# A change to a kernel

A Trainium2 kernel in raw Bass. Each change is traced through the code before it is run; then its result is given, and at the end why.

## The inputs

From the reference program:

~~~python
kernel_name = 'mk_hybrid_d1_jaxref_r4_600c7b'
~~~

The reference program's inputs, by name, type and shape:

~~~text
L0_attn_a_x: float32 [8, 512, 256]
L0_attn_a_wq: float32 [256, 256]
L0_attn_a_wk: float32 [256, 256]
L0_attn_a_wv: float32 [256, 256]
L0_attn_a_wo: float32 [256, 256]
L0_attn_a_w1: float32 [256, 704]
L0_attn_a_w2: float32 [704, 256]
L0_attn_a_w3: float32 [256, 704]
L0_attn_a_ln1_g: float32 [256]
L0_attn_a_ln1_b: float32 [256]
L0_attn_a_ln2_g: float32 [256]
L0_attn_a_ln2_b: float32 [256]
L0_attn_b_w_q: float32 [256, 256]
L0_attn_b_w_k: float32 [256, 256]
L0_attn_b_w_v: float32 [256, 256]
L0_attn_b_w_o: float32 [256, 256]
L0_ffn_gate_w: float32 [8, 256]
L0_ffn_fc1_w: float32 [8, 1024, 256]
L0_ffn_fc1_b: float32 [8, 1, 1024]
L0_ffn_fc2_w: float32 [8, 1024, 256]
L0_ffn_fc2_b: float32 [8, 1, 256]
~~~

## The kernel

This version passes the check below. Parts that the changes do not touch are left out, as marked.

~~~python
from contextlib import ExitStack
import numpy as np
import concourse.bass as bass
from concourse import mybir
ALU = mybir.AluOpType
ACT = mybir.ActivationFunctionType
AX = mybir.AxisListType
F32 = mybir.dt.float32
BF16 = mybir.dt.bfloat16
U32 = mybir.dt.uint32
F32R = mybir.dt.float32r
P = 128
NSEQ, SEQ, D = 8, 512, 256
NTOK = NSEQ * SEQ
NT = NTOK // P
TPS = SEQ // P
KD = D // P
# ... lines 18 to 21 left out
HID, HIDP = 704, 768
KH = HIDP // P
NE, TOPK, EH = 8, 2, 1024
CAP = TOPK * ((NTOK + NE - 1) // NE)
# ... lines 26 to 32 stand in the diff
SROWS = NPROD * HD
class Program:
    def __init__(self, nc, ctx):
        self.nc, self.ctx, self.prefix, self.sems = nc, ctx, "", []
    def sem(self, name):
        self.sems.append(self.nc.alloc_semaphore(name=self.prefix + name))
        return self.sems[-1]
# ... lines 40 to 43 left out
    def sb(self, name, shape, dt=F32, ctx=None):
        return (ctx or self.ctx).enter_context(self.nc.sbuf_tensor(self.prefix + name, shape, dt))
class Chain:
    def __init__(self, eng, sem, per=0, it=None, start=0):
        self.eng, self.sem, self.base, self.k, self.per = eng, sem, start, 0, per
        self.it = it
    def value(self):
        n = self.base + self.k
        return n if self.it is None else self.it * self.per + n
    def __call__(self, ins):
        ins.then_inc(self.sem, 1)
        self.k += 1
        self.eng.wait_ge(self.sem, self.value())
# ... lines 57 to 60 left out
        self.it, self.per, self.base, self.k = it, per, 0, base
def rstd_steps(link, dve, act_sqrt, stat, mean, rstd, tmp, sq_done):
    me, mo = stat[:, :, 1], stat[:, :, 4]
# ... lines 64 to 67 left out
    link(dve.tensor_tensor(tmp[:, 1, :], stat[:, :, 2], stat[:, :, 5], ALU.add))
    link(dve.tensor_scalar(tmp[:, 1, :], tmp[:, 1, :], 1.0 / D, EPS, ALU.mult, ALU.add))
# ... lines 70 to 73 left out
    link(dve.tensor_tensor(tmp[:, 0, :], rstd[:, :], rstd[:, :], ALU.mult))
    link(dve.tensor_tensor(tmp[:, 0, :], tmp[:, 0, :], tmp[:, 1, :], ALU.mult))
    link(dve.tensor_scalar(tmp[:, 0, :], tmp[:, 0, :], -0.5, 1.5, ALU.mult, ALU.add))
    link(dve.tensor_tensor(rstd[:, :], rstd[:, :], tmp[:, 0, :], ALU.mult))
# ... lines 78 to 84 stand in the diff
    chain, var_ready, sqrt_ready = pr.sem("chain"), pr.sem("var_ready"), pr.sem("sqrt_ready")
    rows_ready = pr.sem("rows_ready")
    rounds = [(src, stats)] + ([(normalised, stat_of_normalised)] if normalised is not None else [])
    with nc.Block() as block:
        @block.sync
# ... lines 90 to 97 stand in the diff
                act.wait_ge(var_ready, n + 1)
                act.activation(st["tmp"][:, 2, :], st["tmp"][:, 1, :], ACT.Sqrt).then_inc(sqrt_ready, 1)
        @block.vector
        def _(dve):
# ... lines 102 to 111 stand in the diff
                def sqrt_back(n=n):
                    dve.wait_ge(sqrt_ready, n + 1)
                rstd_steps(link, dve, to_sqrt, st["stat"], st["mean"], st["rstd"], st["tmp"], sqrt_back)
                if n + 1 < len(rounds):
                    with dve.Fori(0, NSEQ) as b:
                        for i in range(TPS):
                            t = b * TPS + i
                            last = dve.tensor_scalar(normalised[:, bass.ds(t, 1), :], rows[:, bass.ds(t, 1), :],
                                                     st["mean"][:, bass.ds(t, 1)], st["rstd"][:, bass.ds(t, 1)],
                                                     ALU.subtract, ALU.mult)
                        last.then_inc(rows_ready, 1)
                    dve.wait_ge(rows_ready, NSEQ * (2 * n + 2))
    pr.prefix = layer_prefix
def attention_plan(windowed):
    NJ = 8 if windowed else 4
    rounds = 4 if windowed else 8
    per_group = rounds // 4
    units = 8 if windowed else 16
    weight = {"Z": 0, "S": 4 if windowed else 2, "O": 5, "O1": 5, "H": 2, "T": 2, "J1": 4, "J": 4, "V1": 4, "V": 4}
    project = [(k, n, 1) for n in range(2) for k in ("V1", "V")] + [("T", 0, 2), ("T", 1, 2)] \
        + [(k, j, 2) for j in range(NJ) for k in ("J1", "J")]
    others = [("Z", 0, 2)]
    for r in range(rounds):
        for s in range(4):
# ... lines 136 to 140 left out
            for _ in range(3 if windowed else 1):
                if project and 4 * r + s >= (4 if windowed and project[0][2] == 2 else 1):
                    others.append(project.pop(0))
        if r:
            others.append(("O", r - 1, 0))
    others += [("O1", rounds - 1, 0)] + ([("H", 2, 0)] if windowed else []) + [("O", rounds - 1, 0), ("H", 3, 0)]
    assert not project
    maxima = []
    for i in range(TPS):
        for m in range(units):
            maxima.append(("M", i * units + m, 1))
            if i and m == units // 2:
                maxima.append(("N", i - 1, 1))
    begin = BEGIN[windowed]
    total = sum(weight[k] for k, _, _ in others) - begin
    plan, done, taken = [], -begin, 0
    for unit in others:
        plan.append(unit)
        done += weight[unit[0]]
        want = len(maxima) * max(0, done) // total
# ... lines 161 to 167 stand in the diff
    UPT = 8 if windowed else 16
    MU = TPS * UPT + TPS
    RND = 4 if windowed else 8
    RPG = RND // 4
    SU = 4 * RND
    NJ = 8 if windowed else 4
# ... lines 174 to 181 stand in the diff
    links = lambda plan: sum(LINKS.get(k, 0) + 4 * (k == "M" and n % UPT == UPT - 1) for k, n, _ in plan)
    def first(it, c):
        return type(it) is int and it == 0 and c == 0
    def order(eng, unit, link=None):
        per = x_units(step_plan)
        def steps(plan, it, c, x, looped=False):
# ... lines 188 to 191 left out
        x0 = x = x_units(ahead_of_all)
        if link:
            link.start(None, 0, 0)
        steps(ahead_of_all, 0, 0, 0)
        with eng.Fori(0, NSEQ // 2 - 1) as it:
            if link:
                link.start(it, 2 * links(step_plan), links(ahead_of_all))
            for c in range(2):
                x = steps(step_plan, it, c, x, looped=True)
            if link:
                assert link.k == links(ahead_of_all) + link.per, (link.k, link.per)
        it = NSEQ // 2 - 1
        x = x0 + per * (NSEQ - 2)
        if link:
            link.start(None, 0, links(ahead_of_all) + links(step_plan) * (NSEQ - 2))
        x = steps(only(0, 1), it, 0, x)
        steps(only(0), it, 1, x)
    with ExitStack() as ctx:
        sb = lambda n, s, d=F32: pr.sb(n, s, d, ctx)
# ... lines 211 to 219 stand in the diff
        v_ones = sb("v_ones", [P, 2, TPS, NH, 2 * HD])
        probs = sb("probs", [P, 2, 4, 2 * SEQ])
        row_max = sb("row_max", [P, TPS, NH])
        neg_max = sb("neg_max", [P, 2, NH])
        neg_parts = sb("neg_parts", [P, TPS, 3, NH], BF16)
        maxT = sb("maxT", [3 * NH, SEQ], BF16)
        headsT = sb("headsT", [P, 2, SEQ])
        recip = sb("recip", [P, TPS, 4])
# ... lines 228 to 237 stand in the diff
                                                 pr.sem("z_turned"))
        x_done, x_free = pr.sem("bank7_done"), pr.sem("bank7_read")
        zT_ready, v_ready = pr.sem("zT_ready"), pr.sem("v_ready")
# ... lines 241 to 247 left out
        scoresT_done, probs_ready, values_done = pr.sem("scoresT_done"), pr.sem("probs_ready"), pr.sem("values_done")
        headsT_ready, cat_turned, catT_ready = pr.sem("headsT_ready"), pr.sem("cat_turned"), pr.sem("catT_ready")
        out_done, out_added = pr.sem("out_done"), pr.sem("out_added")
# ... lines 251 to 268 stand in the diff
                                          ].rearrange("c p t -> p c t"), parts[:, g]).then_inc(parts_out[g], 16)
                def load_half(half, it, c):
                    s = c % 2
                    heads_ = slice(half * NH // 2, (half + 1) * NH // 2)
                    for qk in range(2):
                        sp.wait_ge(parts_out[qk * KD + half], (it * 2 + c) * 16 + 16)
                    for qk in range(2):
                        stack = (q_stack, k_stack)[qk]
                        for n in range(NPROD):
                            part = (Q_PARTS, K_PARTS)[qk][n]
                            sp.dma_start(stack[n * HD:(n + 1) * HD, s, heads_],
                                         qk_parts[s, qk, part, half * P:(half + 1) * P].rearrange("(h d) t -> d h t", d=HD)
                                         ).then_inc(stack_in[s][half], 16)
                def step(it, c, project=True):
                    sp.wait_ge(scoresT_done, (it * 2 + c) * SU + 1)
                    load_half(1, it, c + 1)
                    if project:
                        for half in range(KD):
                            sp.wait_ge(stack_in[c % 2][half], (it + c // 2) * LOADS + LOADS)
                        for g in range(NPJ):
                            store_parts(g, it, c + 2)
                        sp.wait_ge(scoresT_done, (it * 2 + c) * SU + SU // 2 + 1)
# ... lines 291 to 296 left out
                    store_parts(g, 0, 1)
                load_half(0, 0, 1)
                with sp.Fori(0, NSEQ // 2 - 1) as it:
# ... lines 300 to 305 stand in the diff
                pool.wait_ge(setup_done, 1)
                pool.memset(k_stack[SROWS:SROWS + 32, :, :, :], 1.0).then_inc(setup_done, 1)
                pool.wait_ge(setup_done, 2)
                if windowed:
                    pool.wait_ge(weights_in, 16 * NW)
                def scale_rows(b):
                    if not windowed:
                        return
                    pool.wait_ge(z_normed, b + 1)
                    for i in range(TPS):
                        ins = pool.tensor_tensor(z[:, i, :], z[:, i, :], gain[:, 0, :], ALU.mult)
                    ins.then_inc(z_scaled, 1)
                    pool.wait_ge(z_scaled, b + 1)
                    for i in range(TPS):
                        ins = pool.tensor_tensor(z[:, i, :], z[:, i, :], gain[:, 1, :], ALU.add)
                    ins.then_inc(z_ready, 1)
                def load_max(it, c):
                    pool.wait_ge(max_done, (it * 2 + c) * MU + MU)
                    pool.sem_inc(passed, 1)
                    for k in range(3):
                        pool.dma_start(q_stack[SROWS + k:SROWS + k + 1, c % 2],
                                       maxT[k * NH:(k + 1) * NH, :]).then_inc(max_in[c % 2], 16)
                scale_rows(0)
                scale_rows(1)
                load_max(0, 0)
                with pool.Fori(0, NSEQ // 2 - 1) as it:
                    for c in range(2):
                        scale_rows(it * 2 + c + 2)
                        load_max(it, c + 1)
                load_max(NSEQ // 2 - 1, 1)
            @block.scalar
            def _(act):
                def unit(kind, n, it, c, x):
                    b = it * 2 + c
                    if kind == "T":
                        act.wait_ge(x_done, x + 1)
                        act.activation(zT[:, n, :], psum[:, 7, :], ACT.Copy).then_inc(x_free, 1)
                    elif kind == "V":
                        act.wait_ge(x_done, x + 1)
                        act.activation(v_ones[:, c % 2, 2 * n:2 * n + 2, :, 0:HD],
                                       psum[:, 7, :].rearrange("p (i h d) -> p i h d", i=2, h=NH),
                                       ACT.Copy).then_inc(x_free, 1)
                    elif kind == "S":
                        r, s = n // 4, n % 4
                        act.wait_ge(scoresT_done, b * SU + n + 2)
                        if r >= 2:
                            act.wait_ge(values_done, b * RND + r - 1)
                        act.activation(probs[:, r % 2, s, :],
                                       psum[:, 2 + 2 * (n % 2):4 + 2 * (n % 2), :].rearrange("p a c -> p (a c)"),
                                       ACT.Exp, scale=SCALE).then_inc(probs_ready, 1)
                    elif kind == "O" and n % RPG == RPG - 1:
                        act.wait_ge(values_done, b * RND + n + 1)
                        act.activation(headsT[:, n // RPG % 2, :], psum[:, 6, :], ACT.Copy).then_inc(headsT_ready, 1)
                    elif kind == "G":
                        act.wait_ge(cat_turned, b * KD + n + 1)
                        act.activation(catT[:, n, :], psum[:, 2 + n, :], ACT.Copy).then_inc(catT_ready, 1)
                order(act, unit)
            @block.vector
            def _(dve):
                if windowed:
                    dve.wait_ge(weights_in, 16 * NW)
                    dve.tensor_copy(window_bf[:], rows[:, 0:2, :]).then_inc(window_ready, 1)
                    dve.wait_ge(window_ready, 1)
                link = LoopChain(dve, chain)
                def split(whole, g, b, read):
                    slot = parts[:, g]
                    link(dve.tensor_copy(slot[:, 0, :], whole))
                    read(dve.tensor_tensor(rows[:, 0, :], whole, slot[:, 0, :], ALU.subtract))
                    link(dve.tensor_copy(slot[:, 1, :], rows[:, 0, :]))
                    dve.tensor_tensor(slot[:, 2, :], rows[:, 0, :], slot[:, 1, :], ALU.subtract
                                      ).then_inc(parts_ready, 1)
                    dve.wait_ge(parts_ready, b * NPJ + g + 1)
# ... lines 378 to 383 stand in the diff
                                                    stats["mean"][:, bass.ds(t, 1)], stats["rstd"][:, bass.ds(t, 1)],
                                                    ALU.subtract, ALU.mult)
                        ins.then_inc(z_normed, 1)
                    elif kind == "J":
                        g = n // 2 if windowed else n
                        dve.wait_ge(x_done, x + 1)
                        if windowed and n % 2 == 0:
                            dve.tensor_tensor(rows[:, 1, :], psum[:, 7, :], rope[:, 0, :], ALU.mult
                                              ).then_inc(x_free, 1)
                            return
                        if windowed:
                            link_free = dve.tensor_tensor(rows[:, 2, :], psum[:, 7, :], rope[:, 1, :], ALU.mult)
                            link_free.then_inc(x_free, 1)
                            dve.wait_ge(x_free, x + 1)
                            link(dve.tensor_tensor(rows[:, 1, :], rows[:, 1, :], rows[:, 2, :], ALU.add))
                            whole, read = rows[:, 1, :], link
# ... lines 400 to 404 left out
                        if not first(it, c):
                            dve.wait_ge(parts_out[g], b * 16)
                        split(whole, g, b, read)
                    elif kind == "M":
# ... lines 409 to 411 left out
                        if windowed:
# ... lines 413 to 435 left out
                    elif kind == "H":
                        dve.wait_ge(x_done, x + 1)
# ... lines 438 to 440 left out
                        dve.tensor_tensor(out, by_token[:, :, :, 0:HD],
                                          recip[:].rearrange("p i (h o) -> p i h o", o=1).broadcast_to((P, TPS, 4, HD)),
                                          ALU.mult).then_inc(x_free, 1)
                        dve.wait_ge(x_free, x + 1)
                    elif kind == "W":
                        dve.wait_ge(out_done, b * 2 + n + 1)
                        res = src[:, bass.ds(b * TPS + 2 * n, 2), :]
# ... lines 448 to 450 left out
                        for i in range(2):
                            row_statistics(dve, next_stat, src, b * TPS + 2 * n + i)
                order(dve, unit, link)
                dve.tensor_copy(recip[:, 0, 0:1], row_max[:, 0, 0:1]).then_inc(out_added, 1)
                dve.wait_ge(out_added, 2 * NSEQ + 3)
            @block.tensor
            def _(pe):
                pe.wait_ge(weights_in, 16 * NW)
                pe.wait_ge(setup_done, 2)
                if windowed:
# ... lines 461 to 464 left out
                def bank7_free(x):
                    if not (type(x) is int and x == 0):
                        pe.wait_ge(x_free, x)
                def unit(kind, n, it, c, x):
                    b = it * 2 + c
                    s = c % 2
                    if kind == "T":
                        if n == 0:
                            pe.wait_ge(z_ready if windowed else z_normed, b + 1)
                        bank7_free(x)
                        for i in range(TPS):
                            ins = pe.transpose(bank7[:, i * P:(i + 1) * P], z[:, i, n * P:(n + 1) * P],
                                               cst["ident"][:])
                        ins.then_inc(x_done, 1)
                    elif kind in ("J1", "J"):
                        g, swapped = (n // 2, n % 2) if windowed else (n, 0)
                        col = (g // KD * (2 if windowed else 1) + swapped) * D + (g % KD) * P
# ... lines 482 to 485 left out
                        ins = pe.matmul(bank7, wqk[:, k, col:col + P], zT[:, k, :], start=(k == 0), stop=(k == KD - 1))
                        if kind == "J":
                            ins.then_inc(x_done, 1)
                    elif kind in ("V1", "V"):
# ... lines 490 to 493 left out
                        for k in range(KD):
                            ins = pe.matmul(bank7[:, i * D:(i + 1) * D],
                                            zT[:, k, (2 * n + i) * P:(2 * n + i + 1) * P], wv[:, k, :],
                                            start=(k == 0), stop=(k == KD - 1))
                        if kind == "V":
                            ins.then_inc(x_done, 1)
                    elif kind == "M":
# ... lines 501 to 504 left out
                        if k >= 2 or not first(it, c):
                            pe.wait_ge(max_done, b * MU + k - 1)
                        bank = psum[:, k % 2, :]
                        if windowed:
                            pe.matmul(bank, cst["ident_bf"][:], window_bf[:, 0, :], start=True, stop=False)
# ... lines 510 to 520 left out
                    elif kind == "N":
# ... lines 522 to 525 left out
                        pe.transpose(psum[:, k % 2, :].bitcast(BF16)[0:3 * NH, 0:P],
                                     neg_parts[:, n].rearrange("p c h -> p (c h)"),
                                     cst["ident_bf"][:]).then_inc(scores_done, 1)
                    elif kind == "S":
# ... lines 530 to 532 left out
                        if n == 1 and not first(it, c):
# ... lines 534 to 536 left out
                        for a in range(2):
                            bank = psum[:, 2 + 2 * (n % 2) + a, :]
                            if windowed:
                                pe.matmul(bank, cst["ident_bf"][:], window_bf[:, 1, :], start=True, stop=False)
                                for m in range(2):
                                    j = 2 * a + m
                                    w_ = min(2 * P, SEQ - j * P)
# ... lines 544 to 574 left out
                    elif kind == "H":
# ... lines 576 to 580 left out
                        ins.then_inc(x_done, 1)
# ... lines 582 to 596 left out
def swiglu(pr, name, x_dram, h_res, stats, w, cst, psum):
    nc = pr.nc
    pr.prefix = name
    with ExitStack() as ctx:
        sb = lambda n, s, d=F32: pr.sb(n, s, d, ctx)
        w1, w3, w2 = sb("w1", [P, KD, HIDP]), sb("w3", [P, KD, HIDP]), sb("w2", [P, KH, D])
        gain = sb("gain", [P, 2, D])
# ... lines 604 to 609 left out
        x_rows = sb("x_rows", [P, 2, TPS, D])
# ... lines 611 to 618 left out
        x_in = [pr.sem("x_in0"), pr.sem("x_in1")]
        statistics(pr, name + "s_", h_res, stats,
                   loads=[(gain[:], w["gain"], gain_in), (w1[:], w["w1"], up_in), (w3[:], w["w3"], up_in),
# ... lines 622 to 626 left out
        with nc.Block() as block:
            @block.sync
            def _(sp):
                def load_x(b, s):
                    sp.dma_start(x_rows[:, s], x_dram[bass.ds(b * SEQ, SEQ), :].rearrange("(i p) d -> p i d", p=P)
                                 ).then_inc(x_in[s], 16)
                for s in range(2):
                    load_x(s, s)
                with sp.Fori(0, NSEQ // 2 - 1) as it:
                    for c in range(2):
                        sp.wait_ge(added, (it * 2 + c) * 2 + 2)
                        load_x(it * 2 + c + 2, c)
            @block.gpsimd
            def _(pool):
                pool.wait_ge(gain_in, 16)
                with pool.Fori(0, NSEQ) as b:
                    pool.wait_ge(z_normed, b + 1)
                    for i in range(TPS):
                        ins = pool.tensor_tensor(z[:, i, :], z[:, i, :], gain[:, 0, :], ALU.mult)
                    ins.then_inc(z_scaled, 1)
                    pool.wait_ge(z_scaled, b + 1)
                    for i in range(TPS):
                        ins = pool.tensor_tensor(z[:, i, :], z[:, i, :], gain[:, 1, :], ALU.add)
                    ins.then_inc(z_ready, 1)
            @block.scalar
            def _(act):
                def turned(b):
                    for k in range(KD):
                        act.wait_ge(z_turned, b * KD + k + 1)
                        act.activation(zT[:, 0, k, :], psum[:, k, :], ACT.Copy).then_inc(zT_high, 1)
                def pair(it, more):
                    for c in range(2):
                        b = it * 2 + c
                        for m in range(KH):
                            act.wait_ge(up_done, b * KH + m + 1)
                            if m >= 2:
                                act.wait_ge(gate_ready, b * KH + m - 1)
                            act.activation(th[:, m % 2, :], psum[:, 2 + 2 * (m % 2), :], ACT.Tanh,
                                           scale=0.5).then_inc(tanh_ready, 1)
                        if more or c == 0:
                            turned(b + 1)
                act.wait_ge(up_in, 32)
                for n, (wt, parts) in enumerate(((w1, w1_parts), (w3, w3_parts))):
                    for k in range(KD):
                        ins = act.activation(parts[:, 0, k, :], wt[:, k, :], ACT.Copy)
                    ins.then_inc(weights_high, 1)
                turned(0)
                all_sequences(act, pair)
            @block.vector
            def _(dve):
# ... lines 677 to 683 left out
                def turned(b):
# ... lines 685 to 688 left out
                def pair(it, more):
                    for c in range(2):
# ... lines 691 to 707 left out
                        dve.wait_ge(x_in[c], it * 16 + 16)
                        for o in range(2):
                            rows = h_res[:, bass.ds(b * TPS + 2 * o, 2), :]
                            dve.tensor_tensor(rows, rows, x_rows[:, c, 2 * o:2 * o + 2, :], ALU.add).then_inc(added, 1)
                        for o in range(2):
                            rows = h_res[:, bass.ds(b * TPS + 2 * o, 2), :]
# ... lines 714 to 730 left out
                dve.wait_ge(counted, NSEQ)
            @block.tensor
            def _(pe):
# ... lines 734 to 769 left out
def experts(pr, name, x_res, stats, w, cst, psum, slots_in, slots_out):
    nc = pr.nc
    pr.prefix = name
# ... lines 773 to 775 left out
    with ExitStack() as ctx:
        sb = lambda n, s, d=F32: pr.sb(n, s, d, ctx)
# ... lines 778 to 790 left out
        statistics(pr, name + "s_", x_res, stats,
                   loads=[(gate[:], w["gate"], tables_in), (count_in[:], w["count"], tables_in),
# ... lines 793 to 796 left out
        pr.prefix = name
# ... lines 798 to 813 left out
        with nc.Block() as block:
            @block.sync
            def _(sp):
                def load_expert(e, s):
                    sp.dma_start(fc1[:, s], w["fc1"][bass.ds(e, 1)].rearrange("o p k h -> p (o k) h")
                                 ).then_inc(fc_in[s], 16)
                    sp.dma_start(fc2[:, s], w["fc2"][bass.ds(e, 1)].rearrange("o p k h -> p (o k) h")
                                 ).then_inc(fc_in[s], 16)
                def load_rows(n, s):
                    sp.dma_start(rows_in[:, s], slots_in[bass.ds(n * SEG, SEG), :].rearrange("(i p) d -> p i d", p=P)
                                 ).then_inc(rows_loaded[s], 16)
                sp.wait_ge(scattered, 16 * TOPK * NT)
                for s in range(2):
                    load_rows(s, s)
                def step(it, c, more):
                    n = it * 4 + c
                    if more or c < 2:
                        sp.wait_ge(rows_turned, n * KD + KD)
                        load_rows(n + 2, c % 2)
                    sp.wait_ge(out_ready, n * 2 + 4)
                    sp.dma_start(slots_out[bass.ds(n * SEG, SEG), :].rearrange("(i p) d -> p i d", p=P),
                                 rows_out[:, c % 2]).then_inc(out_stored[c % 2], 16)
                    if c % 2 and more:
                        load_expert(it * 2 + c // 2 + 2, c // 2)
                with sp.Fori(0, NSTEP // 4 - 1) as it:
                    for c in range(4):
                        step(it, c, True)
                for c in range(4):
                    step(NSTEP // 4 - 1, c, False)
            @block.gpsimd
            def _(pool):
                for s in range(2):
                    pool.wait_ge(out_stored[s], 16 * NSTEP // 2 + 16)
                for g in range(NT * TOPK):
                    t, k = g // TOPK, g % TOPK
                    if g >= NG:
                        pool.wait_ge(added, g - NG + 1)
                    pool.indirect_dma_start(
                        out=picked[:, g % NG, :], out_offset=None, in_=slots_out[:, :],
                        in_offset=bass.IndirectOffsetOnAxis(gather_at[:, k, t:t + 1], 0),
                        bounds_check=NE * CAP - 1, oob_is_err=False,
                    ).then_inc(gathered[g % NG], 16)
            @block.scalar
            def _(act):
                act.wait_ge(bias_in, 32)
                with act.Fori(0, NE // 2) as it:
                    for c in range(4):
                        n = it * 4 + c
                        for m in range(KE):
                            act.wait_ge(up_done, n * KE + m + 1)
                            act.sem_inc(passed, 1)
                            act.activation(hidT[:, m, :], psum[:, 2 + m % 4, :], ACT.Relu,
                                           bias=bias1[:, bass.ds(it * 2 + c // 2, 1), m:m + 1].rearrange("p a b -> p (a b)"),
                                           ).then_inc(hid_ready, 1)
            @block.vector
            def _(dve):
                def turned(n):
# ... lines 871 to 876 left out
                def split_fc1(e, s, loads):
                    dve.wait_ge(fc_in[s], loads * 32)
# ... lines 879 to 921 left out
                dve.wait_ge(added, NT * TOPK)
                row_statistics(dve, stats["stat"], x_res, NT - 1).then_inc(added, 1)
                dve.wait_ge(added, NT * TOPK + 1)
            @block.tensor
            def _(pe):
                def turn(n, s, loads):
                    pe.wait_ge(rows_loaded[s], loads * 16)
# ... lines 929 to 967 left out
def route(pr, name, x_res, z_all, stats, gate, count_in, tables_in, cst, psum, scatter_at, gather_at, weight, big,
          slots_in, scattered):
    nc = pr.nc
    pr.prefix = name
    with ExitStack() as ctx:
        sb = lambda n, s, d=F32: pr.sb(n, s, d, ctx)
# ... lines 974 to 978 left out
        top = sb("top", [P, NT, TOPK])
        choice = sb("choice", [P, NT, TOPK])
        onehot = sb("onehot", [P, TOPK, NT, NE])
        run = sb("run", [P, 2, NT, NE])
        before = sb("before", [P, TOPK, NT, NE])
        small = sb("small", [P, 4, NT])
        loc = sb("loc", [P, TOPK, NT])
        slot = sb("slot", [P, 2, NT])
        valid = sb("valid", [P, TOPK, NT])
# ... lines 988 to 994 left out
        with nc.Block() as block:
            @block.gpsimd
            def _(pool):
                with pool.Fori(0, NSEQ // 2) as it:
                    for c in range(2):
                        b = it * 2 + c
                        pool.wait_ge(z_normed, b + 1)
                        pool.tensor_copy(z_all[:, bass.ds(b * TPS, TPS), :], z[:, c]).then_inc(z_kept, 1)
                pool.wait_ge(z_kept, NSEQ + 1)
                for k in range(TOPK):
                    pool.wait_ge(slots_ready, k + 1)
                    for t in range(NT):
                        pool.indirect_dma_start(
                            out=slots_in[:, :], out_offset=bass.IndirectOffsetOnAxis(scatter_at[:, k, t:t + 1], 0),
                            in_=z_all[:, t, :], in_offset=None, bounds_check=NE * CAP - 1, oob_is_err=False,
                        ).then_inc(scattered, 16)
            @block.scalar
            def _(act):
                with act.Fori(0, NSEQ // 2) as it:
                    for c in range(2):
                        b = it * 2 + c
                        for k in range(KD):
                            act.wait_ge(z_turned, b * KD + k + 1)
                            act.activation(zT[:, c, k, :], psum[:, 2 * c + k, :], ACT.Copy).then_inc(zT_ready, 1)
                act.wait_ge(gap_ready, 1)
                act.activation(small[:, 1, :], small[:, 0, :], ACT.Exp).then_inc(exp_ready, 1)
            @block.vector
            def _(dve):
                def normalise(b, c):
                    for i in range(TPS):
                        t = b * TPS + i
                        ins = dve.tensor_scalar(z[:, c, i:i + 1, :], x_res[:, bass.ds(t, 1), :],
                                                stats["mean"][:, bass.ds(t, 1)], stats["rstd"][:, bass.ds(t, 1)],
                                                ALU.subtract, ALU.mult)
                    ins.then_inc(z_normed, 1)
                def pair(it, more):
                    for c in range(2):
# ... lines 1032 to 1037 left out
                        link(dve.tensor_copy(logits[:], psum[:, 4, 0:TPS * NE].rearrange("p (i e) -> p i e", e=NE)))
# ... lines 1039 to 1050 left out
                with dve.Fori(0, NSEQ // 2 - 1) as it:
                    pair(it, True)
                pair(NSEQ // 2 - 1, False)
# ... lines 1054 to 1056 left out
                iota = count_in[:, 2 * P:2 * P + NE].rearrange("p (o e) -> p o e", o=1).broadcast_to((P, NT, NE))
                for k in range(TOPK):
                    link(dve.tensor_tensor(onehot[:, k], iota, choice[:, :, k:k + 1].broadcast_to((P, NT, NE)),
                                           ALU.is_equal))
                total = sb("total", [P, 1, NE])
                def count_before(k):
                    held, other = onehot[:, k], 0
                    step = 1
                    while step < NT:
                        dst = run[:, other]
                        dve.tensor_copy(dst[:, 0:step], held[:, 0:step])
                        link(dve.tensor_tensor(dst[:, step:], held[:, step:], held[:, 0:NT - step], ALU.add))
                        held, other, step = dst, 1 - other, step * 2
                    if k == 0:
                        link(dve.tensor_copy(total[:], held[:, NT - 1:NT]))
                        dve.tensor_tensor(before[:, k], held, onehot[:, k], ALU.subtract).then_inc(before_ready, 1)
                    else:
                        link(dve.tensor_tensor(before[:, k], held, onehot[:, k], ALU.subtract))
                        dve.tensor_tensor(before[:, k], before[:, k], total[:].broadcast_to((P, NT, NE)),
                                          ALU.add).then_inc(before_ready, 1)
                    dve.wait_ge(before_ready, k + 1)
                def find_slots(k):
                    dve.wait_ge(places_done, k + 1)
                    link(dve.tensor_tensor(run[:, 0], psum[:, 5 + k, 0:NT * NE].rearrange("p (t e) -> p t e", e=NE),
                                           onehot[:, k], ALU.mult))
                    link(dve.tensor_reduce(loc[:, k, :], run[:, 0], AX.X, ALU.add))
                    link(dve.scalar_tensor_tensor(out=slot[:, 0, :], in0=choice[:, :, k], scalar=float(CAP),
                                                  in1=loc[:, k, :], op0=ALU.mult, op1=ALU.add))
                    link(dve.tensor_scalar(valid[:, k, :], loc[:, k, :], float(CAP), None, ALU.is_lt))
# ... lines 1086 to 1101 left out
            @block.tensor
            def _(pe):
                pe.wait_ge(tables_in, 32)
                def turn(b, c):
                    pe.wait_ge(z_normed, b + 1)
                    for k in range(KD):
                        for i in range(TPS):
                            ins = pe.transpose(psum[:, 2 * c + k, i * P:(i + 1) * P],
                                               z[:, c, i, k * P:(k + 1) * P], cst["ident"][:])
                        ins.then_inc(z_turned, 1)
                def pair(it, more):
                    for c in range(2):
# ... lines 1114 to 1119 left out
                        for i in range(TPS):
                            for k in range(KD):
                                ins = pe.matmul(psum[:, 4, i * NE:(i + 1) * NE], zT[:, c, k, i * P:(i + 1) * P],
# ... lines 1123 to 1125 left out
                with pe.Fori(0, NSEQ // 2 - 1) as it:
                    pair(it, True)
                pair(NSEQ // 2 - 1, False)
                for k in range(TOPK):
                    pe.wait_ge(before_ready, k + 1)
                    out = psum[:, 5 + k, 0:NT * NE]
                    pe.matmul(out, count_in[:, 0:P], onehot[:, k].rearrange("p t e -> p (t e)"), start=True, stop=False)
                    pe.matmul(out, count_in[:, P:2 * P], before[:, k].rearrange("p t e -> p (t e)"),
                              start=False, stop=True).then_inc(places_done, 1)
def build(nc, a, upto=99):
    with ExitStack() as ctx:
# ... lines 1137 to 1142 stand in the diff
        stats = {"stat": pr.sb("stat", [P, NT, 6]), "mean": pr.sb("mean", [P, NT]), "rstd": pr.sb("rstd", [P, NT]),
                 "tmp": pr.sb("tmp", [P, 3, NT])}
        stats2 = {"stat": pr.sb("stat2", [P, NT, 6]), "mean": pr.sb("mean2", [P, NT]),
                  "rstd": pr.sb("rstd2", [P, NT]), "tmp": pr.sb("tmp2", [P, 3, NT])}
# ... lines 1147 to 1176 stand in the diff
                   cst, psum)
            pr.end_layer()
        moe = {k: a[k] for k in ("gate", "count", "fc1", "fc2", "bias1", "bias2")}
        if upto >= 3:
# ... lines 1181 to 1188 stand in the diff
            pr.end_layer()
        stored = pr.sem("stored")
        with nc.Block() as block:
            @block.sync
            def _(sp):
                sp.dma_start(a["out"].rearrange("(t p) d -> p t d", p=P), y_res[:]).then_inc(stored, 16)
                sp.wait_ge(stored, 16)
# ... lines 1196 to 1201 left out
def shape_constants():
    f = 1.0 / np.float32(10000.0) ** (np.arange(0, HD, 2, dtype=np.float32) / np.float32(HD))
    angle = np.outer(np.arange(SEQ, dtype=np.float32), f.astype(np.float32)).astype(np.float32)
    cos, sin = np.cos(angle).astype(np.float32), np.sin(angle).astype(np.float32)
    d = np.arange(P) % HD
    rope = np.stack([cos[:, d // 2].T, np.where(d % 2 == 0, -1, 1)[:, None] * sin[:, d // 2].T], 1)
# ... lines 1208 to 1210 left out
    window = np.stack([np.tile(np.where(m, 0.0, MASKED), 2) for m in (by_query, by_key)], 1)
    before = (np.arange(P)[:, None] < np.arange(P)[None, :]).astype(np.float32)
    count = np.concatenate([before, np.ones((P, P)), np.tile(np.arange(NE), (P, 1))], 1)
    return {"rope": rope.astype(np.float32), "window": window.astype(np.float32), "count": count.astype(np.float32),
            "ident": np.eye(P, dtype=np.float32)}
def layouts(i):
    i = {k.replace("L0_", ""): np.asarray(v) for k, v in i.items()}
    swap = np.arange(D) ^ 1
    both = lambda g, b: np.ascontiguousarray(np.broadcast_to(np.stack([g, b])[None], (P, 2, D)))
    fc1 = i["ffn_fc1_w"].transpose(0, 2, 1).reshape(NE, KD, P, EH).transpose(0, 2, 1, 3)
    fc2 = i["ffn_fc2_w"].reshape(NE, KE, P, D).transpose(0, 2, 1, 3)
    wq, wk = i["attn_a_wq"], i["attn_a_wk"]
    return {
        "x": i["attn_a_x"].reshape(NTOK, D),
# ... lines 1225 to 1227 left out
        "w1": by_rows(padded(i["attn_a_w1"], (D, HIDP)), KD), "w3": by_rows(padded(i["attn_a_w3"], (D, HIDP)), KD),
        "w2": by_rows(padded(i["attn_a_w2"], (HIDP, D)), KH),
        "b_qk": by_rows(np.concatenate([i["attn_b_w_q"].T, i["attn_b_w_k"].T], 1), KD),
        "b_v": by_rows(i["attn_b_w_v"].T, KD), "b_o": by_rows(i["attn_b_w_o"].T, KD),
        "gate": by_rows(i["ffn_gate_w"].T, KD),
        "fc1": np.ascontiguousarray(fc1), "fc2": np.ascontiguousarray(fc2),
        "bias1": np.ascontiguousarray(i["ffn_fc1_b"].reshape(NE, KE, P).transpose(2, 0, 1)),
        "bias2": np.ascontiguousarray(np.broadcast_to(i["ffn_fc2_b"].reshape(1, NE, D), (P, NE, D))),
        **shape_constants(),
    }
def kernel(**inputs):
# ... lines 1239 to 1243 left out
    aps["out"] = nc.dram_tensor("out", (NTOK, D), F32, kind="ExternalOutput").ap()
    build(nc, aps)
    r = run_bass_kernel_spmd(nc, [arrays], core_ids=[0])
    return r.results[0]["out"].reshape(NSEQ, SEQ, D)
~~~

## The check

Each version is built for the chip and then run in the instruction-level simulator with its race detector on. The run must end, and the outputs must be finite and agree with the reference within bounds. A version can fail by a data race, a semaphore race, a deadlock, NaN or inf, wrong values, a read of memory that it has not written, or a refusal by the build. The simulator fills memory that was never written with NaN and refuses most reads of bytes that still belong to an earlier tile.

## Change 1, to the kernel above

~~~diff
--- before.py
+++ after.py
@@ -26,7 +26,8 @@
 KE = EH // P
 SPLIT_PRODUCTS = ((0, 0), (0, 1), (1, 0))
 MASKED = -(2.0 ** 127)
-BEGIN = {True: 8, False: 6}
+BEGIN = {True: 3, False: 8}
+SPREAD = 2
 Q_PARTS = (0, 0, 1, 1, 0, 2)
 K_PARTS = (0, 1, 0, 1, 2, 0)
 NPROD = len(Q_PARTS)
@@ -78,7 +79,7 @@
 def row_statistics(dve, stat, rows, t):
     return dve.bn_stats(stat[:, bass.ds(t, 1), :].rearrange("p o c -> p (o c)"),
                         rows[:, bass.ds(t, 1), :].rearrange("p o c -> p (o c)"))
-def statistics(pr, name, src, stats, normalised=None, stat_of_normalised=None, loads=(), pending=()):
+def statistics(pr, name, src, stats, normalised=None, stat_of_normalised=None, loads=(), arrivals=(None,)):
     nc = pr.nc
     layer_prefix = pr.prefix
     pr.prefix = name
@@ -90,8 +91,6 @@
         def _(sp):
             for dst, source, sem in loads:
                 sp.dma_start(dst, source).then_inc(sem, 16)
-            for sem, value in pending:
-                sp.wait_ge(sem, value)
         @block.scalar
         def _(act):
             for n, (_, st) in enumerate(rounds):
@@ -102,10 +101,14 @@
             link = Chain(dve, chain)
             for n, (rows, st) in enumerate(rounds):
                 if normalised is not None:
-                    with dve.Fori(0, NSEQ) as b:
-                        for i in range(TPS):
-                            last = row_statistics(dve, st["stat"], rows, b * TPS + i)
-                        last.then_inc(rows_ready, 1)
+                    shares = arrivals if n == 0 else (None,)
+                    for share, arrived in enumerate(shares):
+                        if arrived is not None:
+                            dve.wait_ge(arrived, 16)
+                        with dve.Fori(share * NSEQ // len(shares), (share + 1) * NSEQ // len(shares)) as b:
+                            for i in range(TPS):
+                                last = row_statistics(dve, st["stat"], rows, b * TPS + i)
+                            last.then_inc(rows_ready, 1)
                     dve.wait_ge(rows_ready, NSEQ * (2 * n + 1))
                 def to_sqrt(ins, n=n):
                     ins.then_inc(var_ready, 1)
@@ -161,7 +164,7 @@
         plan += maxima[taken:want]
         taken = want
     return plan + [("G", 0, 0), ("N", TPS - 1, 1), ("G", 1, 0), ("W", 0, 0), ("W", 1, 0)]
-def attention(pr, name, windowed, src, stats, next_stat, w, cst, psum, qk_parts):
+def attention(pr, name, windowed, src, stats, next_stat, w, cst, psum, qk_parts, row_statistics_and):
     nc = pr.nc
     pr.prefix = name
     NPJ = 2 * KD
@@ -174,8 +177,17 @@
     step_plan = attention_plan(windowed)
     only = lambda *ds: [u for u in step_plan if u[2] in ds]
     shift = lambda plan, d: [(k, n, x + d) for k, n, x in plan]
-    ahead_of_all = shift(only(2), -2) + shift([u for u in only(1) if u[0][0] == "V"], -1) + shift(only(2), -1) \
-        + shift([u for u in only(1) if u[0][0] != "V"], -1)
+    rows_to_parts = shift(only(2), -2)
+    turned = 3
+    then = shift(rows_to_parts[1:], 1)
+    maxima = shift([u for u in only(1) if u[0][0] != "V"], -1)
+    ahead_of_all = rows_to_parts[:turned] + shift(rows_to_parts[:1], 1) + rows_to_parts[turned:] \
+        + shift([u for u in only(1) if u[0][0] == "V"], -1) + then[:len(then) // 2]
+    then = then[len(then) // 2:]
+    while then:
+        ahead_of_all += [then.pop(0)] + maxima[:SPREAD]
+        maxima = maxima[SPREAD:]
+    ahead_of_all += maxima
     BANK7 = "TJVH"
     x_units = lambda plan: sum(k in BANK7 for k, _, _ in plan)
     LINKS = {"J": 2, "H": 1}
@@ -211,9 +223,17 @@
         wqk = sb("wqk", [P, KD, w["qk"].shape[-1]])
         wv = sb("wv", [P, KD, D])
         wo = sb("wo", [P, KD, D])
+        rows = sb("rows", [P, 3, SEQ])
+        weights_in = pr.sem("weights_in")
+        loads = [(wqk[:], w["qk"], weights_in), (wv[:], w["v"], weights_in), (wo[:], w["o"], weights_in)]
+        if windowed:
+            rope = sb("rope", [P, 2, SEQ])
+            gain = sb("gain", [P, 2, D])
+            loads += [(rope[:], w["rope"], weights_in), (gain[:], w["gain"], weights_in),
+                      (rows[:, 0:2, :], w["window"], weights_in)]
+        pending = row_statistics_and(loads)
         z = sb("z", [P, TPS, D])
         zT = sb("zT", [P, KD, SEQ])
-        rows = sb("rows", [P, 3, SEQ])
         parts = sb("parts", [P, NPJ, 3, SEQ], BF16)
         q_stack = sb("q_stack", [P, 2, NH, SEQ], BF16)
         k_stack = sb("k_stack", [P, 2, NH, SEQ], BF16)
@@ -228,10 +248,7 @@
         heads = sb("heads", [P, TPS, D])
         catT = sb("catT", [P, KD, SEQ])
         if windowed:
-            rope = sb("rope", [P, 2, SEQ])
-            gain = sb("gain", [P, 2, D])
             window_bf = sb("window_bf", [P, 2, SEQ], BF16)
-        weights_in = pr.sem("weights_in")
         setup_done, window_ready = pr.sem("setup_done"), pr.sem("window_ready")
         passed = pr.sem("passed")
         z_normed, z_scaled, z_ready, z_turned = (pr.sem("z_normed"), pr.sem("z_scaled"), pr.sem("z_ready"),
@@ -251,18 +268,9 @@
         chain = pr.sem("chain")
         NW = 6 if windowed else 3
         LOADS = 16 * 2 * NPROD
-        loads = [(wqk[:], w["qk"], weights_in), (wv[:], w["v"], weights_in), (wo[:], w["o"], weights_in)]
-        if not windowed:
-            statistics(pr, name + "s_", src, stats, loads=loads)
         with nc.Block() as block:
             @block.sync
             def _(sp):
-                if windowed:
-                    for dst, source, sem in loads:
-                        sp.dma_start(dst, source).then_inc(sem, 16)
-                    sp.dma_start(rope[:], w["rope"]).then_inc(weights_in, 16)
-                    sp.dma_start(gain[:], w["gain"]).then_inc(weights_in, 16)
-                    sp.dma_start(rows[:, 0:2, :], w["window"]).then_inc(weights_in, 16)
                 def store_parts(g, it, c):
                     sp.wait_ge(parts_ready, (it * 2 + c) * NPJ + g + 1)
                     sp.dma_start(qk_parts[c % 2, g // KD, :, g % KD * P:(g % KD + 1) * P, :
@@ -300,6 +308,8 @@
                     step(it, 0)
                     step(it, 1)
                 step(NSEQ // 2 - 1, 0, project=False)
+                if pending:
+                    sp.wait_ge(*pending)
             @block.gpsimd
             def _(pool):
                 pool.memset(v_ones[:, :, :, :, HD:], 1.0).then_inc(setup_done, 1)
@@ -378,6 +388,8 @@
                 def unit(kind, n, it, c, x):
                     b = it * 2 + c
                     if kind == "Z":
+                        if not first(it, c):
+                            dve.wait_ge(x_done, x)
                         for i in range(TPS):
                             t = b * TPS + i
                             ins = dve.tensor_scalar(z[:, i:i + 1, :], src[:, bass.ds(t, 1), :],
@@ -1137,6 +1149,7 @@
         pr = Program(nc, ctx)
         psum = ctx.enter_context(nc.psum_tensor("banks", [P, 8, SEQ], F32))
         y_res = pr.sb("y_res", [P, NT, D])
+        zero = pr.sb("zero", [P, D // 2])
         consts = pr.sb("consts", [P, P])
         ident_bf = pr.sb("ident_bf", [P, P], BF16)
         cst = {"ident": consts, "ident_bf": ident_bf}
@@ -1147,30 +1160,39 @@
         qk_parts = nc.dram_tensor("qk_parts", (2, 2, 3, D, SEQ), BF16, kind="Internal").ap()
         slots_in = nc.dram_tensor("slots_in", (NE * CAP, D), F32, kind="Internal").ap()
         slots_out = nc.dram_tensor("slots_out", (NE * CAP, D), F32, kind="Internal").ap()
-        x_in, zero_ready, zeroed, ident_ready = pr.sem("x_in"), pr.sem("zero_ready"), pr.sem("zeroed"), pr.sem("ident_ready")
-        with ExitStack() as first:
-            x_res = pr.sb("x_res", [P, NT, D], F32, first)
-            zero = pr.sb("zero", [P, 8 * D], F32, first)
-            with nc.Block() as block:
-                @block.sync
-                def _(sp):
-                    sp.dma_start(x_res[:], a["x"].rearrange("(t p) d -> p t d", p=P)).then_inc(x_in, 16)
-                    sp.dma_start(consts[:], a["ident"]).then_inc(x_in, 16)
-                    sp.wait_ge(zero_ready, 1)
-                    for r in range(8):
-                        sp.dma_start(slots_in.rearrange("(r p j) d -> r p (j d)", p=P, r=8)[r], zero[:]
-                                     ).then_inc(zeroed, 16)
-                @block.vector
-                def _(dve):
-                    dve.memset(zero[:], 0.0).then_inc(zero_ready, 1)
-                    dve.wait_ge(x_in, 32)
-                    dve.tensor_copy(ident_bf[:], consts[:]).then_inc(ident_ready, 1)
-                    dve.wait_ge(ident_ready, 1)
-            statistics(pr, "sa_", x_res, stats, y_res, stats2, pending=[(zeroed, 128)])
+        def input_statistics(loads):
+            shares = 4
+            x_in = [pr.sem(f"x_in{h}") for h in range(shares)]
+            ident_in, zero_ready, zeroed, ident_ready = (pr.sem("ident_in"), pr.sem("zero_ready"), pr.sem("zeroed"),
+                                                         pr.sem("ident_ready"))
+            with ExitStack() as first:
+                x_res = pr.sb("x_res", [P, NT, D], F32, first)
+                x_rows = a["x"].rearrange("(t p) d -> p t d", p=P)
+                with nc.Block() as block:
+                    @block.sync
+                    def _(sp):
+                        sp.dma_start(consts[:], a["ident"]).then_inc(ident_in, 16)
+                        for h in range(shares):
+                            tiles = slice(h * NT // shares, (h + 1) * NT // shares)
+                            sp.dma_start(x_res[:, tiles], x_rows[:, tiles]).then_inc(x_in[h], 16)
+                    @block.gpsimd
+                    def _(pool):
+                        pool.memset(zero[:], 0.0).then_inc(zero_ready, 1)
+                        pool.wait_ge(zero_ready, 1)
+                    @block.vector
+                    def _(dve):
+                        dve.wait_ge(ident_in, 16)
+                        dve.tensor_copy(ident_bf[:], consts[:]).then_inc(ident_ready, 1)
+                        dve.wait_ge(ident_ready, 1)
+                fill = [(slots_in.rearrange("(r p j) (c d) -> r p (j c) d", p=P, r=8, c=2)[r],
+                         zero[:].rearrange("p (o d) -> p o d", o=1).broadcast_to((P, 2 * NE * CAP // (8 * P), D // 2)), zeroed)
+                        for r in range(8)]
+                statistics(pr, "sa_", x_res, stats, y_res, stats2, loads=loads + fill, arrivals=x_in)
+            return zeroed, 128
         if upto >= 1:
             attention(pr, "a_", True, y_res, stats2, stats["stat"],
                       {"qk": a["a_qk"], "v": a["a_v"], "o": a["a_o"], "rope": a["rope"], "gain": a["ln1"],
-                       "window": a["window"]}, cst, psum, qk_parts)
+                       "window": a["window"]}, cst, psum, qk_parts, input_statistics)
             pr.end_layer()
         if upto >= 2:
             swiglu(pr, "f_", a["x"], y_res, stats, {"w1": a["w1"], "w3": a["w3"], "w2": a["w2"], "gain": a["ln2"]},
@@ -1181,8 +1203,8 @@
             experts(pr, "m_", y_res, stats, moe, cst, psum, slots_in, slots_out)
             pr.end_layer()
         if upto >= 4 or upto == -2:
-            attention(pr, "b_", False, y_res, stats, stats["stat"], {"qk": a["b_qk"], "v": a["b_v"], "o": a["b_o"]}, cst, psum,
-                      qk_parts)
+            attention(pr, "b_", False, y_res, stats, stats["stat"], {"qk": a["b_qk"], "v": a["b_v"], "o": a["b_o"]},
+                      cst, psum, qk_parts, lambda loads: statistics(pr, "sb_", y_res, stats, loads=loads))
             pr.end_layer()
         if upto >= 5:
             experts(pr, "n_", y_res, stats, moe, cst, psum, slots_in, slots_out)
~~~

### Trace

1. The diff, in order.
   - `BEGIN` becomes 3/8 and `SPREAD` = 2: plan positions of M and N (banks 0, 1).
   - `statistics`: `pending` goes and `arrivals` comes; the first pass becomes several Fori loops incrementing `rows_ready`.
   - `attention`: new parameter `row_statistics_and`, and `ahead_of_all` reordered.
   - Weight tiles, `rows`, `rope`, `gain` and `weights_in` are allocated earlier; their loads go into `loads`, which a statistics block issues.
   - SP of attention loses the loads and gains `sp.wait_ge(*pending)`.
   - Z gains `dve.wait_ge(x_done, x)`.
   - `build`: `zero` becomes a persistent [128,128] tile, x arrives in four shares, and zero filling becomes eight broadcast DMAs. The two attention calls pass a callback.

2. Input shares. `x_res[:, tiles]` for h covers tiles 8h to 8h+7 and raises `x_in[h]` by 16. Share h waits `x_in[h]` for 16, then runs `Fori(2h, 2h+2)`; t = b*4+i gives 8h to 8h+7. Share 0 reads 0–7, share 3 reads 24–31. Each semaphore has one DMA, so 16 means the whole share landed, as the Trainium skill's DMA page requires. The normalise pass comes after all four.

3. `rows_ready` values. Four loops of two trips give 8, and the wait is 8*(2*0+1) = 8. Normalising gives 16, awaited as 8*2. For n = 1, `shares = (None,)` and Fori(0,8) gives 24, awaited as 8*3. The counts match. For "sb_", `normalised` is None, so the share code is skipped and `rounds` has one entry.

4. Identity and zero. DVE waits `ident_in` 16, copies to `ident_bf`, and waits `ident_ready`. Pool memsets `zero` in SBUF and waits `zero_ready`. Is SP of the next block ordered behind that memset? SP itself has no wait on `zero_ready`. The order rests on the end of `nc.Block()`. Existing code crosses the same join: `normalised` rows written by DVE in one block, and `ident_bf` read by PE in later blocks. Each producer waits for its own last instruction before leaving, so the join covers completion.

5. Fill shapes. CAP = 2*512 = 1024, so NE*CAP = 8192 rows. With r=8 and p=128, j=8. The destination `r p (j c) d` with c=2 is [128,16,128]; j steps 256 and c steps 128, so they merge with step 128. The source is `zero` as [128,1,128] broadcast to (128, 2*8192/1024 = 16, 128). Sizes agree; the repeated side is the source, which the Trainium skill's DMA rules permit, and the destination names each element once. Eight DMAs raise `zeroed` to 128. `return zeroed, 128` reaches `sp.wait_ge(*pending)` at the end of SP's attention block, before the layer ends and long before `experts` scatters into `slots_in`. `zero` is persistent, so the source bytes stay.

6. Weight counts. Windowed `loads` has wqk, wv, wo, rope, gain, window: six, 96 = 16*NW. Non-windowed has three, 48. PE waits the total; windowed Pool and DVE do too. `rows[:, 0:2]` is read after that wait. `rows` is no longer allocated after `z`, but its name and shape are the same. The statistics block does not touch those tiles.

7. Lifetime of `x_res`. It is entered on `first` after the weight tiles and released before `z` is allocated, so `z` and later tiles may reuse its bytes. Its last reader is the DVE normalise pass, closed by `dve.wait_ge(rows_ready, 16)` before the block ends. Its writers were awaited through `x_in`. The prefix is "a_" during the callback; `statistics` restores `layer_prefix`.

8. Space in windowed attention, in bytes. Base: y_res 32768, zero 512, consts 512, ident_bf 256, two statistics sets 2816: 36864. Six products with SROWS+32 within 128 partitions and 8 heads per 128 rows give HD=16, NH=16. Layer: wqk 8192, wv and wo 4096, rows 6144, z and zT 8192, parts 12288, stacks 65536, v_ones 16384, probs 32768, row_max 256, neg_max 128, neg_parts 384, maxT 1024, headsT 4096, recip 64, heads and catT 8192, rope 4096, gain 2048, window_bf 2048: 175936. Total 212800. The SBUF page gives about 208 KiB usable, 212992. It fits by 192 bytes, if nothing unseen is reserved. Every size is a multiple of 32. The margin is thin; a 1024-byte `zero` would exceed it. The peak with `x_res` is far smaller. The other layers grow by 512 bytes; the totals of `swiglu` and `experts` cannot be formed from the printed lines.

9. Ahead order. `rows_to_parts` is Z, T0, T1, then the J units of sequence 0. New order: Z0, T0, T1, Z of sequence 1, J of 0, V of 0, first half of `then`, rest of `then` with two maxima after each, remaining maxima. The multiset equals the old one, so `links(ahead_of_all)` and `x_units(ahead_of_all)` are unchanged. "J1" and "V1" are not substrings of "TJVH", so they count no bank 7 use.

10. Does Z of sequence 1 overwrite `z` under the transposes of sequence 0? At that point x = 2, so DVE waits `x_done` ≥ 2, after T0 and T1 have finished reading. Windowed Pool scaling of sequence 0 precedes T0 through `z_ready`. T1 needs only ACT's read of T0, so DVE's wait cannot be circular. Sequence 0 skips the wait and has no predecessor.

11. Z in a looped step stands first; x counts all bank 7 units before it. PE's plan has them all earlier, and their consumers on DVE and ACT are earlier too. The wait is reachable for sequences 2 and 7 alike. Pool's scaled `z` of the previous sequence was consumed by those same T units.

12. Does T of sequence 1 overwrite `zT` under J or V of sequence 0? V of 0 precedes `then`. ACT writes `zT` only after `x_done` of that T, and matmuls complete in program order by the TensorE page, so J and V of 0 have read. V of sequence 1 runs in the first step before T with offset 2, as `project` lists V first.

13. J pairs split by M. Windowed `then` has 18 units, cut at 9: J1 of 3 ends the first part and J of 3 starts the second. M writes banks 0 and 1 and J bank 7, so a start in one bank leaves the other group's bits alone. DVE J for n=2 and n=3 keeps `rows[:, 1]` across M units; DVE's scratch for M is partly left out, though step plans already mix these kinds.

14. Can maxima wait on something later? M of sequence 0 needs stacks loaded from parts of sequence 0. Those J units all precede. DVE J of sequence 1 waits `parts_out[g]` ≥ 16, the first stores. SP's lines for those first loads are left out; the printed `store_parts(g, 0, 1)` and `load_half(0, 0, 1)` follow them. No M of sequence 0 depends on a J that follows it, so no cycle shows.

15. `BEGIN`. At the last unit `done` equals `total`, so every maximum is placed. Windowed: 35 maxima, Z leaves done at -3, S0 makes 1, and 35*1//total is 0. The first M falls after S0, and the fifth (other head half) near done 28. Of the scores, `load_half(1, it, c + 1)` asks only `b*SU + 1`, which is not held by a later unit than S0 or S1. The first N comes near done 78, after S0 has taken the old maxima. Non-windowed starts later only.

16. Weighing. No fault follows from the printed lines. The riskiest new access is the early Z of sequence 1 into `z`, closed by `dve.wait_ge(x_done, x)` with x = 2. The remaining doubt is the 192-byte space margin and unseen waits in M and N. The forecast is that the version passes.

Verdict before the run: it passes the check (chance of passing: 80 in 100).

### Result

The version passed the check.

## Why change 1 passed

A near version was refused by the build:

~~~text
AssertionError: ran out of SBUF while allocating tensor a_window_bf (dt.bfloat16[128, 2, 512]); need 2048B, have 1568B (base=227776, top=229344)
  line 1193, in build: attention(pr, "a_", True, y_res, stats2, stats["stat"],
  line 251, in attention: window_bf = sb("window_bf", [P, 2, SEQ], BF16)
  line 222, in <lambda>: sb = lambda n, s, d=F32: pr.sb(n, s, d, ctx)
  line 46, in sb: return (ctx or self.ctx).enter_context(self.nc.sbuf_tensor(self.prefix + name, shape, dt))
~~~

From that version to this one:

~~~diff
--- before.py
+++ after.py
@@ -1150,5 +1150,5 @@
         psum = ctx.enter_context(nc.psum_tensor("banks", [P, 8, SEQ], F32))
         y_res = pr.sb("y_res", [P, NT, D])
-        zero = pr.sb("zero", [P, D])
+        zero = pr.sb("zero", [P, D // 2])
         consts = pr.sb("consts", [P, P])
         ident_bf = pr.sb("ident_bf", [P, P], BF16)
@@ -1185,6 +1185,6 @@
                         dve.tensor_copy(ident_bf[:], consts[:]).then_inc(ident_ready, 1)
                         dve.wait_ge(ident_ready, 1)
-                fill = [(slots_in.rearrange("(r p j) d -> r p j d", p=P, r=8)[r],
-                         zero[:].rearrange("p (o d) -> p o d", o=1).broadcast_to((P, NE * CAP // (8 * P), D)), zeroed)
+                fill = [(slots_in.rearrange("(r p j) (c d) -> r p (j c) d", p=P, r=8, c=2)[r],
+                         zero[:].rearrange("p (o d) -> p o d", o=1).broadcast_to((P, 2 * NE * CAP // (8 * P), D // 2)), zeroed)
                         for r in range(8)]
                 statistics(pr, "sa_", x_res, stats, y_res, stats2, loads=loads + fill, arrivals=x_in)
~~~

The tightest place is SBUF in the windowed attention. Change 1 turns `zero` into a tile that lives through the whole program. It must stay because the fill DMAs still read it until `sp.wait_ge(*pending)`, so its bytes come on top of every attention tile.

The near version had `zero` as `[P, D]`, 1024 bytes per partition. Its message names `a_window_bf`: it needs 2048 bytes but has 229344 − 227776 = 1568, so 480 are missing. `pr.sb("zero", [P, D // 2])` gives back 512. The base then falls to 227264, and `window_bf` ends at 229312, which is 32 bytes below the top.

The rule, that all live tiles must fit under `top`, comes from the message.

The smaller source still fills the same bytes. The destination is viewed as `r p (j c) d` with `c=2`, and `zero` is broadcast to 16 rows of 128 values, so 16 × 128 = 8 × 256 per partition. Repeating a source is allowed by the Trainium skill's DMA page.

Among the other risks, the early Z of sequence 1 is held by `dve.wait_ge(x_done, x)` with x = 2, after both transposes of sequence 0. No run here removes that wait (not run).

On a chip. No chip run of this version is shown, and a pass in the simulator leaves that open.

The trace in hindsight. The forecast was right. Step 8 decided it: it added the tiles and saw that "a 1024-byte `zero` would exceed it", which is the near version's refusal.

Its margin is false: "It fits by 192 bytes". The message gives a top of 229344, not 229376, and a base that puts the end at 229312, so 32 bytes remain. If the 16 KiB of DMA scratch lies below the tiles, the tile sum of 212800 is 128 bytes short of what the base implies; the printed lines do not show where those bytes go.

Step 13 names the wrong pair. The loop `ahead_of_all += [then.pop(0)] + maxima[:SPREAD]` puts its first M after J of 3, so no M stands between J of 2 and J of 3; the DVE pairs that keep `rows[:, 1]` across M units there are 4 with 5 and 6 with 7. The last sentence of step 6 holds only for the compute engines, since SP of the statistics block starts the loads into those tiles. Neither slip changes the forecast.

Steps 13 to 15 rested partly on left-out lines for M, for the first part loads and for the plan. The pass settles the space doubt and, for this run, the waits in M and N.

To carry over. When a change makes a temporary tile live through the program, add its bytes to the fullest layer, and take the limit from the allocator's own top rather than from a rounded capacity.
